# A change to a kernel

A Trainium2 kernel in Tile. Each change is traced through the code before it is run; then its result is given, and at the end why.

## The inputs

From the reference program:

~~~python
kernel_name = 'mk_adj_preln_d2_adj_64_eb52b3'
_drawn_inputs = setup_inputs
def setup_inputs(seed: int = 0):
    np.random.seed(seed)
    _w = jnp.asarray
    def _rec_inputs():
        import jax
        import jax.numpy as jnp
        _gk = jax.random.key(seed)
        x = -0.006082 + 1.001 * jax.random.normal(jax.random.fold_in(_gk, 1), (128, 128, 64), jnp.float32)
        _a = jax.random.bernoulli(jax.random.fold_in(_gk, 2), 0.0625, (128, 128, 128))
        _a = jnp.logical_or(_a, jnp.swapaxes(_a, -1, -2))
        _a = jnp.logical_or(_a, jnp.eye(128, dtype=bool))
        _af = _a.astype(jnp.float32)
        _af = _af * jax.random.uniform(jax.random.fold_in(_gk, 3), (128, 128, 128), jnp.float32, 0.05, 4.42607)
        adj = _af
        return x, adj
    x, adj = _rec_inputs()
    def _L0_gnn_setup():
        import jax, jax.numpy as jnp
        import numpy as np
        key = jax.random.key(seed)
        ks = jax.random.split(key, 6)
        B, N, F, H, O = (2, 512, 64, 192, 64)
        x = jax.random.normal(ks[0], (B, N, F), dtype=jnp.float32)
        adj = jax.random.normal(ks[1], (B, N, N), dtype=jnp.float32)
        W1 = jax.random.normal(ks[2], (2 * F, H), dtype=jnp.float32) * (1.0 / np.sqrt(2 * F))
        b1 = jax.random.normal(ks[3], (H,), dtype=jnp.float32) * 0.02
        W2 = jax.random.normal(ks[4], (H, O), dtype=jnp.float32) * (1.0 / np.sqrt(H))
        b2 = jax.random.normal(ks[5], (O,), dtype=jnp.float32) * 0.02
        return {'x': x, 'adj': adj, 'W1': W1, 'b1': b1, 'W2': W2, 'b2': b2}
    _L0_gnn_all = _L0_gnn_setup()
    _L0_gnn_in = {k: v for k, v in _L0_gnn_all.items() if k in ('W1', 'b1', 'W2', 'b2', )}
    del _L0_gnn_all
    def _L1_gnn_setup():
        import jax, jax.numpy as jnp
        import numpy as np
        B, N, F_IN, F_OUT = (32, 2048, 64, 64)
        key = jax.random.key(seed)
        k1, k2, k3 = jax.random.split(key, 3)
        vertices = jax.random.normal(k1, (B, N, F_IN), dtype=jnp.float32)
        g_mat = jax.random.uniform(k2, (B, N, N), dtype=jnp.float32)
        W = jax.random.normal(k3, (F_OUT, F_IN), dtype=jnp.float32) * (1.0 / np.sqrt(F_IN))
        return {'vertices': vertices, 'g_mat': g_mat, 'W': W}
    _L1_gnn_all = _L1_gnn_setup()
    _L1_gnn_in = {k: v for k, v in _L1_gnn_all.items() if k in ('W', )}
    del _L1_gnn_all
    return {
        "x": x,
        "adj": adj,
        "L0_gnn_W1": _L0_gnn_in["W1"],
        "L0_gnn_b1": _L0_gnn_in["b1"],
        "L0_gnn_W2": _L0_gnn_in["W2"],
        "L0_gnn_b2": _L0_gnn_in["b2"],
        "L1_gnn_W": _L1_gnn_in["W"],
    }
def setup_inputs(seed=0):
    import zlib
    import numpy as np
    out = dict(_drawn_inputs(seed))
    spreads = {}
    factors = {}
    for name, (base, spread) in spreads.items():
        noise = np.random.default_rng([zlib.crc32(name.encode()), seed]).standard_normal(out[name].shape)
        drawn = base * np.exp(spread * noise) if base else spread * noise
        out[name] = jnp.asarray(drawn.astype(out[name].dtype))
    for name, factor in factors.items():
        out[name] = (out[name] * factor).astype(out[name].dtype)
    return out
~~~

## The kernel

This version passes the check below. Parts that the changes do not touch are left out, as marked.

~~~python
from contextlib import ExitStack
import concourse.bass as bass
import concourse.tile as tile
from concourse import mybir
from concourse.masks import make_identity, make_upper_triangular
from concourse._compat import with_exitstack
F32 = mybir.dt.float32
F16 = mybir.dt.float16
BF16 = mybir.dt.bfloat16
I32 = mybir.dt.int32
AF = mybir.ActivationFunctionType
ALU = mybir.AluOpType
AX = mybir.AxisListType
PSUM = bass.MemoryType.PSUM
DRAM = bass.MemoryType.DRAM
P = 128
F = 64
H = 192
O = 64
# ... lines 20 to 30 stand in the diff
OV0 = 1024.0
@with_exitstack
def tile_kernel(ctx: ExitStack, tc: tile.TileContext, x, adj, W1, b1, W2, b2, W, out):
# ... lines 34 to 41 stand in the diff
    pz = pctx.enter_context(tc.tile_pool(name="pz", bufs=3, space=PSUM))
    px = pctx.enter_context(tc.tile_pool(name="px", bufs=2, space=PSUM))
    def ct(shape, dt, name):
        return const.tile(shape, dt, tag=name, name=name)
    prep_ctx = ExitStack()
    prep = prep_ctx.enter_context(tc.tile_pool(name="prep", bufs=1))
    def pt_(shape, dt, name):
        return prep.tile(shape, dt, tag=name, name=name)
    def misc(shape, dt, name):
        return px.tile(shape, dt, tag="px", name=name)
    ident = ct([P, P], F32, "ident")
    make_identity(nc, ident)
    ident16 = ct([P, P], F16, "ident16")
    nc.vector.tensor_copy(ident16, ident)
    tri = ct([P, P], F16, "tri")
    make_upper_triangular(nc, tri, 1.0, diag=True)
    nc.vector.memset(tri[0:64, 64:128], 0.0)
    nc.vector.scalar_tensor_tensor(tri, ident, POS0, tri, ALU.mult, ALU.add)
    half = ct([P, 2], F16, "half")
# ... lines 61 to 63 left out
    iop = ct([P, 1], F32, "iop")
    nc.gpsimd.iota(iop, [[0, 1]], base=0, channel_multiplier=1, allow_small_or_imprecise_dtypes=True)
    ec = ct([P, 32], F16, "ec")
    nc.gpsimd.iota(ec, [[1, 32]], base=int(OV0 + POS0) + CAP + 1, channel_multiplier=0, allow_small_or_imprecise_dtypes=True)
    eps = ct([P, 1], F32, "eps")
    nc.gpsimd.memset(eps, EPS)
    w1 = pt_([P, H], F32, "w1")
    wa = pt_([P, H], F32, "wa")
    wb = pt_([P, H], F32, "wb")
    b1b = pt_([P, H], F32, "b1b")
    b2b = pt_([P, O], F32, "b2b")
    w2a = ct([P, O], F32, "w2a")
    w2b = ct([P, P], F32, "w2b")
    wl = pt_([P, P], F32, "wl")
    wlt = ct([P, P], F32, "wlt")
# ... lines 79 to 81 left out
    nc.scalar.dma_start(b1b, b1.unsqueeze(0).to_broadcast([P, H]))
# ... lines 83 to 106 left out
    nc.vector.tensor_copy(si[:, H:], si[:, P:H])
    pc = misc([P, 2, P], F32, "pc")
    nc.tensor.transpose(pc[:, 0, :], si[:, 0:P], ident)
    nc.tensor.transpose(pc[:, 1, :], si[:, P:], ident)
    sic = pt_([P, 2], F32, "sic")
    nc.vector.tensor_copy(sic, pc[:, :, 0])
    nc.vector.tensor_scalar(w2a, w2a, sic[:, 0:1], None, ALU.mult)
    nc.vector.tensor_scalar(w2b, w2b, sic[:, 1:2], None, ALU.mult)
    pw = misc([P, P], F32, "pw")
    nc.tensor.transpose(pw, wl, ident)
    nc.vector.tensor_copy(wlt, pw)
    def split2(hi, lo, src):
        nc.vector.tensor_copy(hi, src)
        nc.vector.tensor_tensor(lo, src, hi, ALU.subtract)
    wA = ct([P, 2, H], F16, "wA")
    wC = ct([P, 2, H], F16, "wC")
    nc.vector.tensor_tensor(wa, wa, wb, ALU.add)
    nc.vector.tensor_tensor(wa, wa, sc, ALU.mult)
    split2(wA[:, 0, :], wA[:, 1, :], wa)
    nc.vector.scalar_tensor_tensor(wb, wb, -1.0, sc, ALU.mult, ALU.mult)
    split2(wC[:, 0, :], wC[:, 1, :], wb)
    nc.vector.tensor_tensor(b1b, b1b, sc, ALU.mult)
    bh = pt_([P, 2, H], F16, "bh")
    split2(bh[:, 0, :], bh[:, 1, :], b1b)
    bpat = pt_([P, H], F16, "bpat")
    nc.vector.tensor_scalar(bpat, bh[:, 0, :], ident[:, 2 * RB : 2 * RB + 1], None, ALU.mult)
    nc.vector.scalar_tensor_tensor(
        bpat, bh[:, 1, :], ident[:, 2 * RB + 1 : 2 * RB + 2], bpat, ALU.mult, ALU.add
# ... lines 135 to 138 left out
    nc.vector.tensor_tensor(b2r, b2b, b2h[:, 0, :], ALU.subtract)
    nc.vector.tensor_copy(b2h[:, 1, :], b2r)
    nc.vector.tensor_tensor(b2r, b2r, b2h[:, 1, :], ALU.subtract)
    nc.vector.tensor_copy(b2h[:, 2, :], b2r)
    b2p = ct([P, O], BF16, "b2p")
    nc.vector.tensor_scalar(b2p, b2h[:, 0, :], ident[:, 0:1], None, ALU.mult)
    for i in (1, 2):
        nc.vector.scalar_tensor_tensor(
# ... lines 147 to 166 stand in the diff
        AS.append(t)
    pat = pt_([P, P], F16, "pat")
    ones2 = pt_([P, 1], F32, "ones2")
    nc.vector.tensor_tensor(
        ones2, ident[:, 2 * RB : 2 * RB + 1], ident[:, 2 * RB + 1 : 2 * RB + 2], ALU.add
    )
    for c0, n in BLK:
        nc.vector.tensor_tensor(pat[:, c0 : c0 + n], ident[:, 0:n], ident[:, RB : RB + n], ALU.add)
    nc.vector.tensor_scalar(pat, pat, ones2, None, ALU.add)
    seg_at, seg_e = [], []
    at = e = 0
    for c, w in SEGS:
        seg_at.append(at)
        seg_e.append(e)
        at += c * w
        e += c
# ... lines 183 to 205 stand in the diff
        nc.vector.tensor_scalar(room[:, 0:w], room[:, 0:w], float(c), None, ALU.add)
    prep_ctx.close()
    flagD = tc.dram_tile([1, B], F32, name="flagD")
# ... lines 209 to 215 stand in the diff
        g = t * G + i * HG
        nc.sync.dma_start(d["adj", i], adj[g : g + HG].rearrange("b j k -> j b k"))
    def s0_adjt(t, i):
        d = groups[t]
        a = sp.tile([P, HG, P], F32, tag="adjT", name=f"adjT{t}_{i}", bufs=2)
        pt = misc([P, HG, P], F32, f"pt{t}_{i}")
        for q in range(HG):
# ... lines 223 to 230 stand in the diff
    def s0_w(t, i):
        d = groups[t]
        w = sp.tile([P, HG, P], F16, tag="Ws", name=f"Ws{t}_{i}", bufs=2)
        pt = misc([P, HG, P], F32, f"pW{t}_{i}")
        for q in range(HG):
            nc.tensor.matmul(pt[:, q, :], d["maskT", i][:, q, :], tri, start=True, stop=True)
# ... lines 237 to 244 stand in the diff
        for q in range(HG):
# ... lines 246 to 252 stand in the diff
        nc.vector.tensor_scalar(T, X, float(CAP), float(CAP), ALU.max, ALU.subtract)
        nc.vector.tensor_scalar(C, X, float(CAP), None, ALU.min)
        b["f"] = sp.tile([P, sb], F16, tag="f", name=f"f{n}", bufs=2)
        nc.vector.tensor_scalar(b["f"], T[:, :, 0], OV0, None, ALU.add)
        o = sp.tile([P, sb], F32, tag="o", name=f"o{n}", bufs=1)
        nc.vector.tensor_tensor(o, T[:, :, 0], T[:, :, 1], ALU.add)
        k1 = sp.tile([P, sb], F32, tag="k1", name=f"k1{n}", bufs=1)
        nc.vector.scalar_tensor_tensor(k1, C[:, :, 0], 16.0, C[:, :, 1], ALU.mult, ALU.add)
        nc.vector.scalar_tensor_tensor(k1, o, 256.0, k1, ALU.mult, ALU.add)
        key = sp.tile([P, sb], F32, tag="key", name=f"key{n}", bufs=1)
        nc.vector.tensor_scalar(key, k1, 128.0, iop, ALU.mult, ALU.add)
        pk = misc([sb, P], F32, f"pk{n}")
        nc.tensor.transpose(pk, key, ident)
        b["ks"] = sp.tile([sb, P], F32, tag="ks", name=f"ks{n}", bufs=1)
        nc.vector.tensor_copy(b["ks"], pk)
        b["st"] = sp.tile([sb, P], F32, tag="st", name=f"st{n}", bufs=1)
    def s0_sort(n, i):
        b = batches[n]
        s = b["st"][:, 8 * i : 8 * i + 8]
        nc.vector.max(out=s, in_=b["ks"])
        if i < P // 8 - 1:
            nc.vector.match_replace(
# ... lines 275 to 310 stand in the diff
            b["jD"][i * G : (i + 1) * G, :]
            .rearrange("g r -> (g r)")
            .unsqueeze(0)
            .to_broadcast([P, G * P]),
        )
        d["W"] = sp.tile([P, G, P], F16, tag="W", name=f"W{t}", bufs=2)
# ... lines 317 to 329 stand in the diff
        nc.scalar.activation(d["permT"][:, i * HG : (i + 1) * HG, :], pt, AF.Copy)
    def norm(src, name):
        shape = [P, G, F]
        sm = sp.tile([P, G], F32, tag="sm", name=f"sm{name}")
        nc.vector.tensor_reduce(sm, src, AX.X, ALU.add)
        mean = sp.tile([P, G], F32, tag="mean", name=f"mean{name}")
        nc.vector.tensor_scalar(mean, sm, 1.0 / F, None, ALU.mult)
# ... lines 337 to 343 stand in the diff
        nc.scalar.activation(sd, vs, AF.Sqrt, bias=eps, scale=1.0 / F)
        rs = sp.tile([P, G], F32, tag="rs", name=f"rs{name}")
        nc.vector.reciprocal(rs, sd)
        xn = sp.tile(shape, F32, tag="xn", name=f"xn{name}", bufs=1)
        nc.gpsimd.tensor_tensor(xn, xc, rs.unsqueeze(2).to_broadcast(shape), ALU.mult)
# ... lines 349 to 355 stand in the diff
        xn = norm(d["x"], f"a{t}")
        d["hp"] = sp.tile([P, G, 2, F], F16, tag="hp", name=f"hp{t}", bufs=1)
        nc.scalar.activation(d["hp"][:, :, 0, :], xn, AF.Relu)
# ... lines 359 to 426 stand in the diff
        nc.vector.tensor_scalar(ov[:, :, 64:128], d["W"][:, :, 64:128], thr, None, ALU.is_ge)
        nc.vector.tensor_tensor(
            ov[:, :, 64:128],
            ov[:, :, 64:128],
            b["f"][:, i * G : (i + 1) * G].unsqueeze(2).to_broadcast([P, G, 64]),
            ALU.mult,
        )
        d["WT"] = sp.tile([P, G, P], F16, tag="WT", name=f"WT{t}", bufs=2)
# ... lines 435 to 467 stand in the diff
            if c * w * HG > 200 or c == 1:
# ... lines 469 to 475 stand in the diff
                    )
# ... lines 477 to 506 stand in the diff
                for (c, w), at in zip(SEGS, seg_at):
                    k = min(w, r0 + n) - r0
                    if k <= 0:
                        continue
                    if k == w and c * w == k * c and r0 == 0:
                        if run is None:
                            run = [at, at + c * w]
                        else:
                            run[1] = at + c * w
                    else:
                        todo.append((at, c, w, k))
                for at, c, w, k in todo:
# ... lines 519 to 529 stand in the diff
        n = max(len(o) for o in ops_list)
        for i in range(n):
            for ops in ops_list:
                if i < len(ops):
                    o, l, r, st = ops[i]
                    nc.tensor.matmul(o, l, r, start=st, stop=i == len(ops) - 1)
    def bank(unit, b):
        t, hf, u = unit["id"]
        z = pz.tile([P, 2, 512], F32, tag="z", name=f"z{t}_{hf}_{u}_{b}")
        if u < 2:
            for i in range(2):
                emit([gather(t, hf, b, z[:, i, :], slice(0, P), 2 * u + i, 0, P)])
        else:
            for i in range(2):
                emit(
                    [
                        gather(t, hf, b, z[:, i, :], slice(0, 64), 2 * i, P, 64),
# ... lines 547 to 554 stand in the diff
            acc = unit[b - 2].rearrange("p g d r -> p (g d r)")
            nc.vector.scalar_tensor_tensor(
                acc, z.rearrange("p g c -> p (g c)"), 0.0, acc, ALU.max, ALU.add
            )
        else:
            acc = unit[0]
            for (c, w), at in zip(SEGS, seg_at):
                zz = z[:, :, at : at + c * w]
                if c == 1:
                    ac = acc[:, :, 0, 0:w]
                    nc.vector.scalar_tensor_tensor(ac, zz, 0.0, ac, ALU.max, ALU.add)
                else:
                    ac = acc[:, :, 0 :: 4 // c, 0:w]
                    nc.vector.scalar_tensor_tensor(
                        ac, zz.rearrange("p g (c w) -> p g c w", c=c), 0.0, ac, ALU.max, ALU.add
                    )
    def fold(unit):
# ... lines 572 to 580 stand in the diff
            g = hf * HG + 2 * u
            dst = d["F0"][:, g : g + 2, :]
        else:
# ... lines 584 to 591 stand in the diff
            b["gD"][i * G : (i + 1) * G, :]
            .rearrange("g r -> (g r)")
# ... lines 594 to 601 stand in the diff
        d = groups[t]
        py = misc([P, G // 2, P], F32, f"py{t}")
        f0 = d["F0"].rearrange("p (q i) r -> p q i r", i=2)
        dd = d["D"].rearrange("p (q i) r -> p q i r", i=2)
        for i in range(2):
            s = slice(i * 64, (i + 1) * 64)
            nc.tensor.matmul(py[s], b2p[0:3, :], dd[:, :, i, :], start=True, stop=False)
            nc.tensor.matmul(py[s], w2a, f0[:, :, i, :], start=False, stop=False)
        nc.tensor.matmul(py, w2b, d["F1"], start=False, stop=True)
        d["yT"] = sp.tile([P, G // 2, P], F32, tag="yT", name=f"yT{t}", bufs=1)
        nc.scalar.activation(d["yT"], py, AF.Copy)
    def s4_yr(t):
        d = groups[t]
        py = misc([P, G // 2, P], F32, f"pyr{t}")
# ... lines 616 to 622 stand in the diff
        nc.scalar.activation(y[:, 1, :], r, AF.Copy)
        nc.gpsimd.tensor_tensor(y[:, 2, :], r, y[:, 1, :], ALU.subtract)
        d["y3"] = y
    def s4_x1(t):
        d = groups[t]
        pu = misc([P, G, F], F32, f"pu{t}")
        for g in range(G):
            for p in range(3):
                nc.tensor.matmul(
                    pu[:, g, :],
                    d["permT"][:, g, :],
                    d["y3"][:, p, g * 64 : (g + 1) * 64],
# ... lines 635 to 647 stand in the diff
        for g in range(G):
            s = slice((g % 2) * F, (g % 2 + 1) * F)
# ... lines 650 to 663 stand in the diff
            d["x1"].rearrange("p g f -> p (g f)"),
            ALU.add,
        )
        nc.sync.dma_start(out[t * G : (t + 1) * G].rearrange("b n o -> n b o"), ot)
    def S0A(t):
        L = []
        for i in range(2):
            L.append(lambda i=i: s0_load(t, i))
            L.append(lambda i=i: s0_adjt(t, i))
            L.append(lambda i=i: s0_w(t, i))
            L.append(lambda i=i: s0_x(t, i))
        return L
    def S0B(n):
        L = [lambda: s0_key(n)]
# ... lines 678 to 700 stand in the diff
        L.append(lambda: s2_tail(t, hf))
# ... lines 702 to 746 stand in the diff
                for i, f in enumerate(l):
                    merged.append(((i + 0.5) / n, f))
            merged.sort(key=lambda a: a[0])
            merged = [f for _, f in merged]
            steps = []
            for u in range(3):
                unit = {"id": (t, hf, u)}
                steps.append((bank, unit, 0))
                if prev is not None:
                    steps.append((bank, prev, 4))
                    steps.append((fold, prev))
                for b in range(1, 4):
                    steps.append((bank, unit, b))
                prev = unit
            done = 0
            for i, s in enumerate(steps):
# ... lines 763 to 769 left out
    for f in S4(NGR - 1):
# ... lines 771 to 778 left out
    flf = ft([1, B], "flf")
    nc.sync.dma_start(flf, flagD)
    fli = ft([1, B], "fli", I32)
    nc.vector.tensor_scalar(fli, flf, 0.0, None, ALU.max)
    tot = ft([1, 1], "tot", I32)
    nc.vector.tensor_reduce(tot, fli, AX.X, ALU.max)
    def dense_norm(src, h):
# ... lines 786 to 788 left out
        xc = ft([P, F], "xc")
        nc.vector.tensor_scalar(xc, src, sm, None, ALU.subtract)
        sq = ft([P, F], "sq")
# ... lines 792 to 799 left out
    def dense(g):
        xt = ft([P, F], "xt")
        nc.sync.dma_start(xt, x[bass.ds(g, 1)].rearrange("a n f -> n (a f)"))
        at = ft([P, P], "at")
# ... lines 804 to 821 left out
        hT = ft([F, P], "hT")
# ... lines 823 to 847 left out
        s1 = ft([F, P], "s1")
        nc.vector.tensor_copy(s0, hm0)
        nc.vector.tensor_copy(s1, hm1)
        py = pf.tile([P, P], F32, tag="pa", name="fb_py")
# ... lines 852 to 854 left out
        x1 = ft([P, F], "x1")
        nc.vector.tensor_tensor(x1, py[:, 0:O], xt, ALU.add)
        h2 = ft([P, F], "h2")
        dense_norm(x1, h2)
        pg = pf.tile([P, P], F32, tag="pa", name="fb_pg")
        nc.tensor.matmul(pg[0:F, :], h2, atT, start=True, stop=True)
        ag = ft([F, P], "ag")
        nc.vector.tensor_copy(ag, pg[0:F, :])
        po = pf.tile([P, P], F32, tag="pa", name="fb_po")
        nc.tensor.matmul(po[:, 0:O], ag, wlt[0:F, 0:F], start=True, stop=True)
        ot = ft([P, F], "ot")
        nc.vector.tensor_tensor(ot, po[:, 0:O], x1, ALU.add)
        nc.sync.dma_start(out[bass.ds(g, 1)].rearrange("a n f -> n (a f)"), ot)
    any_over = nc.values_load(tot[0:1, 0:1], min_val=0, max_val=P)
    with tc.If(any_over > 0):
        with tc.For_i(0, B, 1) as g:
# ... lines 871 to 875 left out
def kernel(**inputs):
    import numpy as _np
    import concourse.bacc as _bacc
    import concourse.tile as _tile
# ... lines 880 to 882 left out
    arrays, args = {}, []
    for name in _INS:
        a = _np.ascontiguousarray(inputs[name])
        arrays[f"in_{name}_dram"] = a
        args.append(nc.dram_tensor(f"in_{name}_dram", a.shape, _mybir.dt.from_np(a.dtype), kind="ExternalInput").ap())
    for i, (shape, dtype) in enumerate(_OUTS):
        dt = _mybir.dt.from_np(_np.dtype(dtype))
        args.append(nc.dram_tensor(f"out_{i}_dram", shape, dt, kind="ExternalOutput").ap())
    with _tile.TileContext(nc) as tc:
        tile_kernel(tc, *args)
    r = _run(nc, [arrays], core_ids=[0])
    got = tuple(r.results[0][f"out_{i}_dram"] for i in range(len(_OUTS)))
    return got[0]
~~~

## The check

Each version is built for the chip and then run in the instruction-level simulator with its race detector on. The run must end, and the outputs must be finite and agree with the reference within bounds. A version can fail by a data race, a semaphore race, a deadlock, NaN or inf, wrong values, a read of memory that it has not written, or a refusal by the build. The simulator fills memory that was never written with NaN and refuses most reads of bytes that still belong to an earlier tile. Tile gives a tile its slot at its first write; tiles of one tag take their slots in the order in which the code first writes them, while other ready work may be reordered; a deadlock over slots is found when the kernel is built. The race detector takes semaphore waits and drains, with what follows from them, as order. Queue order serves between TensorE's matmuls and transposes, except in the row-tile case below; on another engine it does not order a compute instruction's write after an earlier compute instruction's read, whatever the distance. It also counts as data races, when nothing orders them, two engines on one PSUM bank and 32-partition quadrant, reads included; two matmuls from different row tiles of one tiling mode into one bank and quadrant; and two Pool instructions in which different Q7 cores both read or both write the same 16 partitions, the cores being counted from each operand's start partition. A wait on an engine's compute instruction covers its earlier compute instructions. Most reads of SBUF or PSUM bytes last written under another tensor's name are refused, padding included.

## Change 1, to the kernel above

~~~diff
--- before.py
+++ after.py
@@ -20,11 +20,12 @@
 EPS = 1e-5
 G = 8
 HG = 4
-SB = 32
+FIRST = 32
+ACT3 = (2,)
 CAP = 8
 RB = 47
 BLK = ((0, 47), (47, 47), (94, 34))
-SEGS = ((1, 108), (1, 94), (2, 74), (2, 40), (2, 20), (4, 8), (4, 2))
+SEGS = ((2, 106), (2, 72), (2, 38), (2, 20), (4, 8), (4, 2))
 NT = 512
 NEG = -32768.0
 POS0 = 256.0
@@ -34,8 +35,12 @@
     nc = tc.nc
     B = x.shape[0]
     NGR = B // G
-    sb = min(SB, B)
-    GPB = sb // G
+    NH = 2 * NGR
+    sizes = [min(FIRST, B)]
+    if B > FIRST:
+        sizes.append(B - FIRST)
+    first = [sum(sizes[:n]) // G for n in range(len(sizes))]
+    batch_of = [n for n, z in enumerate(sizes) for _ in range(z // G)]
     const = ctx.enter_context(tc.tile_pool(name="const", bufs=1))
     dr = ctx.enter_context(tc.tile_pool(name="dr", bufs=2, space=DRAM))
     pctx = ctx.enter_context(ExitStack())
@@ -147,20 +152,20 @@
             b2p, b2h[:, i, :], ident[:, i : i + 1], b2p, ALU.mult, ALU.add
         )
     AS = []
-    for i in range(2):
-        t = ct([P, G, 3, H], F16, f"AS{i}")
-        nc.gpsimd.memset(t, 0.0)
+    for i in range(3):
+        t = ct([P, HG, 3, H], F16, f"AS{i}")
+        nc.gpsimd.memset(t[0:64], 0.0)
         nc.scalar.activation(
             t[64:96],
-            bpat[64:96, :].unsqueeze(1).unsqueeze(1).to_broadcast([32, G, 3, H]),
+            bpat[64:96, :].unsqueeze(1).unsqueeze(1).to_broadcast([32, HG, 3, H]),
             AF.Copy,
         )
         nc.scalar.activation(
             t[96:128],
-            ident[96:128, 96 + i * G : 96 + (i + 1) * G]
+            ident[96:128, 96 + i * HG : 96 + (i + 1) * HG]
             .unsqueeze(2)
             .unsqueeze(2)
-            .to_broadcast([32, G, 3, H]),
+            .to_broadcast([32, HG, 3, H]),
             AF.Copy,
             scale=NEG,
         )
@@ -183,23 +188,21 @@
     NE = e
     assert at <= NT
     NTU = at
+    NM = 2 * CAP * P
     MA = []
     for i in range(2):
-        t = ct([P, 2, CAP, P], F16, f"MAm{i}")
+        t = ct([P, NM + NT], F16, f"MA{i}")
         nc.vector.tensor_copy(
-            t.rearrange("p a b r -> p (a b) r"), pat.unsqueeze(1).to_broadcast([P, 2 * CAP, P])
+            t[:, 0:NM].rearrange("p (a r) -> p a r", r=P),
+            pat.unsqueeze(1).to_broadcast([P, 2 * CAP, P]),
         )
-        u = ct([P, NT], F16, f"MAt{i}")
-        nc.vector.memset(u, 0.0)
+        u = t[:, NM:]
         for (c, w), a in zip(SEGS, seg_at):
             nc.vector.tensor_copy(
                 u[:, a : a + c * w].rearrange("p (c w) -> p c w", c=c),
                 pat[:, 0:w].unsqueeze(1).to_broadcast([P, c, w]),
             )
-        MA.append((t, u))
-    CSR = [ct([P, 3, P], F16, f"cs{i}") for i in range(2)]
-    for t in CSR:
-        nc.vector.memset(t, 0.0)
+        MA.append((t[:, 0:NM].rearrange("p (a e r) -> p a e r", a=2, e=CAP), u, t))
     room = ct([P, P], F16, "room")
     nc.vector.memset(room, 0.0)
     for c, w in SEGS:
@@ -209,7 +212,7 @@
     work = ctx.enter_context(ExitStack())
     sp = work.enter_context(tc.tile_pool(name="sp", bufs=2))
     groups = [dict() for _ in range(NGR)]
-    batches = [dict() for _ in range(NGR // GPB)]
+    batches = [dict() for _ in sizes]
     def s0_load(t, i):
         d = groups[t]
         d["adj", i] = sp.tile([P, HG, P], F32, tag="adj", name=f"adj{t}_{i}", bufs=2)
@@ -223,8 +226,8 @@
             nc.tensor.transpose(pt[:, q, :], d["adj", i][:, q, :], ident)
         nc.scalar.activation(a, pt, AF.Copy)
         if i == 0:
-            d["adjD"] = dr.tile([P, G, P], F32, tag="adjD", name=f"adjD{t}", bufs=10)
-            d["WD"] = dr.tile([P, G, P], F16, tag="WD", name=f"WD{t}", bufs=10)
+            d["adjD"] = dr.tile([P, G, P], F32, tag="adjD", name=f"adjD{t}", bufs=NGR)
+            d["WD"] = dr.tile([P, G, P], F16, tag="WD", name=f"WD{t}", bufs=NGR)
         nc.sync.dma_start(d["adjD"][:, i * HG : (i + 1) * HG, :], a)
         d["maskT", i] = sp.tile([P, HG, P], F16, tag="maskT", name=f"maskT{t}_{i}", bufs=2)
         nc.vector.tensor_scalar(d["maskT", i], a, 0.0, None, ALU.is_gt)
@@ -237,8 +240,9 @@
         nc.scalar.activation(w, pt, AF.Copy)
         nc.sync.dma_start(d["WD"][:, i * HG : (i + 1) * HG, :], w)
     def s0_x(t, i):
-        d, b = groups[t], batches[t // GPB]
-        k = t % GPB
+        n = batch_of[t]
+        d, b, sb = groups[t], batches[n], sizes[n]
+        k = t - first[n]
         if k == 0 and i == 0:
             b["X"] = sp.tile([P, sb, 2], F32, tag="X", name=f"X{t}", bufs=2)
         pt = misc([P, HG, 2], F32, f"pX{t}_{i}")
@@ -246,7 +250,7 @@
             nc.tensor.matmul(pt[:, q, :], d["maskT", i][:, q, :], half, start=True, stop=True)
         nc.vector.tensor_copy(b["X"][:, k * G + i * HG : k * G + (i + 1) * HG, :], pt)
     def s0_key(n):
-        b = batches[n]
+        b, sb = batches[n], sizes[n]
         X = b["X"]
         T = sp.tile([P, sb, 2], F32, tag="T", name=f"T{n}", bufs=1)
         C = sp.tile([P, sb, 2], F32, tag="C", name=f"C{n}", bufs=1)
@@ -275,36 +279,63 @@
                 out=b["ks"], in_to_replace=s, in_values=b["ks"], imm_value=-1.0
             )
     def s0_dec(n):
-        b = batches[n]
+        b, sb = batches[n], sizes[n]
         ki = sp.tile([sb, P], I32, tag="ki", name=f"ki{n}", bufs=1)
         nc.vector.tensor_copy(ki, b["st"])
-        di = sp.tile([sb, 4, P], I32, tag="di", name=f"di{n}", bufs=1)
+        di = sp.tile([sb, 4, P], I32, tag="jb", name=f"di{n}", bufs=1)
         nc.vector.tensor_scalar(di[:, 0, :], ki, 127, None, ALU.bitwise_and)
-        nc.vector.tensor_scalar(
-            di[:, 1, :], ki, 7, 15, ALU.logical_shift_right, ALU.bitwise_and
-        )
-        nc.vector.tensor_scalar(
-            di[:, 2, :], ki, 11, 15, ALU.logical_shift_right, ALU.bitwise_and
-        )
+        for i, sh in ((1, 11), (2, 7)):
+            nc.vector.tensor_scalar(
+                di[:, i, :], ki, sh, 15, ALU.logical_shift_right, ALU.bitwise_and
+            )
         nc.vector.tensor_scalar(di[:, 3, :], ki, 15, None, ALU.logical_shift_right)
-        df = sp.tile([sb, 4, P], F16, tag="df", name=f"df{n}", bufs=2)
+        df = sp.tile([sb, 4, P], F16, tag="df", name=f"df{n}", bufs=1)
         nc.vector.tensor_copy(df, di)
         b["df"] = df
+        b["jD"] = dr.tile([sb, P], F16, tag="jD", name=f"jD{n}", bufs=2)
+        nc.sync.dma_start(b["jD"], df[:, 0, :])
+    def s0_ind(n, i):
+        b, sb = batches[n], sizes[n]
+        df = b["df"]
+        if i == 0:
+            b["ind"] = sp.tile([sb, NM + NT], F16, tag="ind", name=f"ind{n}", bufs=1)
+            if NTU < NT:
+                nc.vector.memset(b["ind"][:, NM + NTU :], 0.0)
+        m = b["ind"][:, 0:NM].rearrange("p (a e r) -> p a e r", a=2, e=CAP)
+        u = b["ind"][:, NM:]
+        if i < CAP // 2:
+            for e in (2 * i, 2 * i + 1):
+                nc.vector.tensor_scalar(m[:, :, e, :], df[:, 1:3, :], float(e), None, ALU.is_le)
+        else:
+            i -= CAP // 2
+            (c, w), a, e = SEGS[i], seg_at[i], seg_e[i]
+            for k in range(c):
+                nc.vector.tensor_scalar(
+                    u[:, a + k * w : a + (k + 1) * w],
+                    df[:, 3, 0:w],
+                    float(e + k),
+                    None,
+                    ALU.is_le,
+                )
+    def s0_end(n):
+        b, sb = batches[n], sizes[n]
+        df = b["df"]
+        b["iD"] = dr.tile([sb, NM + NT], F16, tag="iD", name=f"iD{n}", bufs=2)
+        nc.sync.dma_start(b["iD"], b["ind"])
+        dg = sp.tile([sb, P], BF16, tag="dg", name=f"dg{n}", bufs=1)
+        nc.vector.tensor_tensor(dg, df[:, 1, :], df[:, 2, :], ALU.add)
+        nc.vector.tensor_tensor(dg, dg, df[:, 3, :], ALU.add)
+        b["gD"] = dr.tile([sb, P], BF16, tag="gD", name=f"gD{n}", bufs=2)
+        nc.sync.dma_start(b["gD"], dg)
         over = sp.tile([sb, P], F16, tag="over", name=f"over{n}", bufs=1)
         nc.vector.tensor_tensor(over, df[:, 3, :], room[0:sb, :], ALU.subtract)
         fl = sp.tile([sb, 1], F32, tag="fl", name=f"fl{n}", bufs=1)
         nc.vector.tensor_reduce(fl, over, AX.X, ALU.max)
-        nc.sync.dma_start(flagD[:, n * sb : (n + 1) * sb].rearrange("o g -> g o"), fl)
-        dg = sp.tile([sb, P], BF16, tag="dg", name=f"dg{n}", bufs=1)
-        nc.vector.tensor_tensor(dg, df[:, 1, :], df[:, 2, :], ALU.add)
-        nc.vector.tensor_tensor(dg, dg, df[:, 3, :], ALU.add)
-        b["jD"] = dr.tile([sb, P], F16, tag="jD", name=f"jD{n}", bufs=2)
-        b["gD"] = dr.tile([sb, P], BF16, tag="gD", name=f"gD{n}", bufs=2)
-        nc.sync.dma_start(b["jD"], df[:, 0, :])
-        nc.sync.dma_start(b["gD"], dg)
+        g0 = first[n] * G
+        nc.sync.dma_start(flagD[:, g0 : g0 + sb].rearrange("o g -> g o"), fl)
     def s1_perm(t):
-        d, b = groups[t], batches[t // GPB]
-        i = t % GPB
+        d, b = groups[t], batches[batch_of[t]]
+        i = t - first[batch_of[t]]
         jb = sp.tile([P, G, P], F16, tag="jb", name=f"jb{t}", bufs=1)
         nc.sync.dma_start(
             jb.rearrange("p g r -> p (g r)"),
@@ -317,13 +348,10 @@
         nc.sync.dma_start(d["W"], d["WD"])
         d["perm"] = sp.tile([P, G, P], F16, tag="perm", name=f"perm{t}", bufs=2)
         nc.vector.tensor_scalar(d["perm"], jb, iop, None, ALU.is_equal)
-        d["cs"] = CSR[t % 2]
-        r0 = 96 + (t % 2) * G
-        nc.sync.dma_start(d["cs"][r0 : r0 + G, :, :], b["df"][i * G : (i + 1) * G, 1:4, :])
     def s1_permt(t, i):
         d = groups[t]
         if i == 0:
-            d["permT"] = sp.tile([P, G, P], BF16, tag="permT", name=f"permT{t}", bufs=3)
+            d["permT"] = sp.tile([P, G, P], BF16, tag="permT", name=f"permT{t}", bufs=2)
         pt = misc([P, HG, P], F16, f"pp{t}_{i}")
         for q in range(HG):
             nc.tensor.transpose(pt[:, q, :], d["perm"][:, i * HG + q, :], ident16)
@@ -337,7 +365,7 @@
         xc = sp.tile(shape, F32, tag="xc", name=f"xc{name}", bufs=1)
         nc.gpsimd.tensor_tensor(xc, src, mean.unsqueeze(2).to_broadcast(shape), ALU.subtract)
         sq = sp.tile(shape, F32, tag="sq", name=f"sq{name}", bufs=1)
-        nc.gpsimd.tensor_tensor(sq, xc, xc, ALU.mult)
+        nc.scalar.activation(sq, xc, AF.Square)
         vs = sp.tile([P, G], F32, tag="vs", name=f"vs{name}")
         nc.vector.tensor_reduce(vs, sq, AX.X, ALU.add)
         sd = sp.tile([P, G], F32, tag="sd", name=f"sd{name}")
@@ -349,7 +377,7 @@
         return xn
     def s1_load(t):
         d = groups[t]
-        d["x"] = sp.tile([P, G, F], F32, tag="x", name=f"x{t}", bufs=2)
+        d["x"] = sp.tile([P, G, F], F32, tag="x", name=f"x{t}", bufs=1)
         nc.sync.dma_start(d["x"], x[t * G : (t + 1) * G].rearrange("b n f -> n b f"))
     def s1_norm(t):
         d = groups[t]
@@ -359,68 +387,53 @@
         nc.vector.scalar_tensor_tensor(
             d["hp"][:, :, 1, :], xn, 0.0, d["hp"][:, :, 0, :], ALU.max, ALU.subtract
         )
-    def s1_ht(t, q):
+    def s1_ht(t, hf, q):
         d = groups[t]
         if q == 0:
-            d["hT"] = sp.tile([P, G, 2, P], F16, tag="hT", name=f"hT{t}", bufs=1)
-        pt = misc([P, 2, 2, P], F32, f"ph{t}_{q}")
+            d["hT", hf] = sp.tile([P, HG, 2, P], F16, tag="hT", name=f"hT{t}_{hf}", bufs=2)
+        pt = misc([P, 2, 2, P], F32, f"ph{t}_{hf}_{q}")
         for i in range(2):
-            g = 2 * q + i
+            g = hf * HG + 2 * q + i
             l = d["hp"][:, g, :, :].rearrange("p a f -> p (a f)")
             nc.tensor.matmul(pt[:, i, 0, :], l, ident16, start=True, stop=True)
             nc.tensor.matmul(pt[:, i, 1, :], l, d["perm"][:, g, :], start=True, stop=True)
-        nc.scalar.activation(d["hT"][:, 2 * q : 2 * q + 2, :, :], pt, AF.Copy)
-    def s1_ac(t, g):
-        d = groups[t]
-        if g == 0:
-            d["pC"] = sp.tile([P, G, 2, H], F16, tag="pC", name=f"pC{t}", bufs=2)
-        if g % HG == 0:
-            d["pA"] = sp.tile([P, HG, 2, H], F16, tag="pA", name=f"pA{t}_{g}", bufs=2)
-        pp = misc([P, 2, H], F32, f"pac{t}_{g}")
+        nc.scalar.activation(d["hT", hf][:, 2 * q : 2 * q + 2, :, :], pt, AF.Copy)
+    def s1_ac(t, hf, q):
+        d = groups[t]
+        if q == 0:
+            d["pt", hf] = sp.tile([P, HG, 2, 2, H], F16, tag="pt", name=f"pt{t}_{hf}", bufs=3)
+        o = d["pt", hf][:, q]
+        pp = misc([P, 2, H], F32, f"pac{t}_{hf}_{q}")
         for i, w in ((0, wC), (1, wA)):
             for p in range(2):
                 nc.tensor.matmul(
-                    pp[:, 1 - i, :], d["hT"][:, g, i, :], w[:, p, :], start=p == 0, stop=p == 1
+                    pp[:, i, :], d["hT", hf][:, q, i, :], w[:, p, :], start=p == 0, stop=p == 1
                 )
-        for j, q in ((0, d["pA"][:, g % HG]), (1, d["pC"][:, g])):
-            nc.scalar.activation(q[:, 0, :], pp[:, j, :], AF.Copy)
-            nc.vector.tensor_tensor(q[:, 1, :], pp[:, j, :], q[:, 0, :], ALU.subtract)
-    def s1_stack(t, i):
-        d = groups[t]
-        s = slice(i * HG, (i + 1) * HG)
-        if i == 0:
-            d["CS"] = sp.tile([P, G, 2, H], F16, tag="CS", name=f"CS{t}", bufs=2)
+        nc.scalar.activation(o[:, 0], pp, AF.Copy)
+        nc.vector.tensor_tensor(o[:, 1], pp, o[:, 0], ALU.subtract)
+    def s1_stack(t, hf):
+        d, b = groups[t], batches[batch_of[t]]
+        hh = 2 * t + hf
+        src = d["pt", hf]
+        cs = d["CS", hf] = sp.tile([P, HG, 2, H], F16, tag="CS", name=f"CS{t}_{hf}", bufs=3)
         for p in range(2):
             for kb in range(2):
                 nc.sync.dma_start(
-                    d["CS"][p * 64 : (p + 1) * 64, s, kb, :],
-                    d["pC"][kb * 64 : (kb + 1) * 64, s, p, :],
+                    cs[p * 64 : (p + 1) * 64, :, kb, :], src[kb * 64 : (kb + 1) * 64, :, p, 0, :]
                 )
-            for b, (r0, n) in enumerate(BLK):
+            for i, (r0, n) in enumerate(BLK):
                 nc.sync.dma_start(
-                    AS[t % 2][p * RB : p * RB + n, s, b, :], d["pA"][r0 : r0 + n, :, p, :]
+                    AS[hh % 3][p * RB : p * RB + n, :, i, :], src[r0 : r0 + n, :, p, 1, :]
                 )
-    def s1_invalid(t):
-        d = groups[t]
-        m, u = MA[t % 2]
-        s = slice(96, 128)
-        for kb in range(2):
-            for e in range(CAP):
-                nc.vector.tensor_scalar(
-                    m[s, kb, e, :], d["cs"][s, 1 - kb, :], float(e), None, ALU.is_le
-                )
-        for (c, w), a, e in zip(SEGS, seg_at, seg_e):
-            for i in range(c):
-                nc.vector.tensor_scalar(
-                    u[s, a + i * w : a + (i + 1) * w],
-                    d["cs"][s, 2, 0:w],
-                    float(e + i),
-                    None,
-                    ALU.is_le,
-                )
+    def s1_silence(t, hf):
+        b = batches[batch_of[t]]
+        hh = 2 * t + hf
+        g0 = (t - first[batch_of[t]]) * G + hf * HG
+        r0 = 96 + (hh % 3) * HG
+        nc.sync.dma_start(MA[hh % 2][2][r0 : r0 + HG, :], b["iD"][g0 : g0 + HG, :])
     def s2_wt(t):
-        d, b = groups[t], batches[t // GPB]
-        i = t % GPB
+        d, b = groups[t], batches[batch_of[t]]
+        i = t - first[batch_of[t]]
         ov = sp.tile([P, G, P], F16, tag="ov", name=f"ov{t}", bufs=1)
         thr = POS0 + CAP + 1
         nc.vector.tensor_scalar(ov[:, :, 0:64], d["W"][:, :, 0:64], thr, OV0, ALU.is_ge, ALU.mult)
@@ -435,33 +448,34 @@
         nc.vector.tensor_tensor(d["WT"], ov, d["W"], ALU.add)
     def s2_pos(t, hf, q):
         d = groups[t]
-        g = hf * HG + q
         if q == 0:
-            d["pm", hf] = sp.tile([P, HG, 3, P], F16, tag="pm", name=f"pm{t}_{hf}", bufs=1)
-        pt = misc([P, 3, P], F32, f"pm{t}_{g}")
-        for kb in range(2):
-            for p in range(2):
-                nc.tensor.matmul(
-                    pt[p * 64 : (p + 1) * 64, kb, :],
-                    d["W"][:, g, kb * 64 : (kb + 1) * 64],
-                    d["perm"][:, g, :],
-                    start=True,
-                    stop=True,
-                )
-        nc.tensor.matmul(pt[:, 2, :], d["WT"][:, g, :], d["perm"][:, g, :], start=True, stop=True)
-        nc.scalar.activation(d["pm", hf][:, q, :, :], pt, AF.Copy)
+            d["pn", hf] = sp.tile([P, HG, 2, P], F16, tag="pn", name=f"pn{t}_{hf}", bufs=1)
+        pt = misc([P, 2, 2, P], F32, f"pm{t}_{hf}_{q}")
+        for i in range(2):
+            g = hf * HG + 2 * q + i
+            nc.tensor.matmul(pt[:, i, 0, :], d["W"][:, g, :], d["perm"][:, g, :], start=True, stop=True)
+            nc.tensor.matmul(pt[:, i, 1, :], d["WT"][:, g, :], d["perm"][:, g, :], start=True, stop=True)
+        nc.scalar.activation(d["pn", hf][:, 2 * q : 2 * q + 2, :, :], pt, AF.Copy)
+        if q == 1:
+            d["pm", hf] = sp.tile([P, 2, HG, P], F16, tag="pm", name=f"pm{t}_{hf}", bufs=2)
+            for kb in range(2):
+                for p in range(2):
+                    nc.sync.dma_start(
+                        d["pm", hf][p * 64 : (p + 1) * 64, kb, :, :],
+                        d["pn", hf][kb * 64 : (kb + 1) * 64, :, 0, :],
+                    )
     def s2_main(t, hf, b):
         d = groups[t]
         kb, dh = b // 2, b % 2
-        o = sp.tile([P, 4, HG, P], F16, tag="OH", name=f"OH{t}_{hf}_{b}", bufs=6)
+        o = sp.tile([P, 4, HG, P], F16, tag="OH", name=f"OH{t}_{hf}_{b}", bufs=9)
         d["OH", hf, b] = o
         for i in range(4):
             nc.vector.tensor_scalar(
-                o[:, i], d["pm", hf][:, :, kb, :], POS0 + 4 * dh + i + 1, None, ALU.is_equal
+                o[:, i], d["pm", hf][:, kb, :, :], POS0 + 4 * dh + i + 1, None, ALU.is_equal
             )
     def s2_tail(t, hf):
         d = groups[t]
-        o = sp.tile([P, HG, NT], F16, tag="OH", name=f"OH{t}_{hf}_4", bufs=6)
+        o = sp.tile([P, HG, NT], F16, tag="OH", name=f"OH{t}_{hf}_4", bufs=9)
         d["OH", hf, 4] = o
         v = OV0 + POS0 + CAP + 1
         for (c, w), a, e in zip(SEGS, seg_at, seg_e):
@@ -469,7 +483,7 @@
                 for i in range(c):
                     nc.vector.tensor_scalar(
                         o[:, :, a + i * w : a + (i + 1) * w],
-                        d["pm", hf][:, :, 2, 0:w],
+                        d["pn", hf][:, :, 1, 0:w],
                         v + e + i,
                         None,
                         ALU.is_equal,
@@ -477,30 +491,29 @@
             else:
                 nc.vector.tensor_tensor(
                     o[:, :, a : a + c * w].rearrange("p g (c w) -> p g c w", c=c),
-                    d["pm", hf][:, :, 2, 0:w].unsqueeze(2).to_broadcast([P, HG, c, w]),
+                    d["pn", hf][:, :, 1, 0:w].unsqueeze(2).to_broadcast([P, HG, c, w]),
                     ec[:, e : e + c].unsqueeze(1).unsqueeze(3).to_broadcast([P, HG, c, w]),
                     ALU.is_equal,
                 )
     def gather(t, hf, b, zt, part, gi, h0, hn):
         d = groups[t]
-        g = hf * HG + gi
         hs = slice(h0, h0 + hn)
         ops = []
-        m, u = MA[t % 2]
-        a = AS[t % 2]
+        m, u, _ = MA[(2 * t + hf) % 2]
+        a = AS[(2 * t + hf) % 3]
         if b < 4:
             kb, dh = b // 2, b % 2
             o = d["OH", hf, b]
-            ops.append((zt[part], d["CS"][:, g, kb, hs], o[:, :, gi, :], True))
+            ops.append((zt[part], d["CS", hf][:, gi, kb, hs], o[:, :, gi, :], True))
             zv = zt[part].rearrange("p (d r) -> p d r", d=4)
             for bi, (r0, n) in enumerate(BLK):
                 ops.append(
-                    (zv[:, :, r0 : r0 + n], a[:, g, bi, hs], m[:, kb, 4 * dh : 4 * dh + 4, r0 : r0 + n], False)
+                    (zv[:, :, r0 : r0 + n], a[:, gi, bi, hs], m[:, kb, 4 * dh : 4 * dh + 4, r0 : r0 + n], False)
                 )
         else:
             o = d["OH", hf, 4]
             for p in range(2):
-                ops.append((zt[part][:, 0:NTU], d["pC"][:, g, p, hs], o[:, gi, 0:NTU], p == 0))
+                ops.append((zt[part][:, 0:NTU], d["pt", hf][:, gi, p, 0, hs], o[:, gi, 0:NTU], p == 0))
             for bi, (r0, n) in enumerate(BLK):
                 run = None
                 todo = []
@@ -519,11 +532,11 @@
                     zz = zt[part][:, at : at + c * w].rearrange("p (c w) -> p c w", c=c)
                     uu = u[:, at : at + c * w].rearrange("p (c w) -> p c w", c=c)
                     ops.append(
-                        (zz[:, :, r0 : r0 + k], a[:, g, bi, hs], uu[:, :, r0 : r0 + k], False)
+                        (zz[:, :, r0 : r0 + k], a[:, gi, bi, hs], uu[:, :, r0 : r0 + k], False)
                     )
                 if run is not None:
                     ops.append(
-                        (zt[part][:, run[0] : run[1]], a[:, g, bi, hs], u[:, run[0] : run[1]], False)
+                        (zt[part][:, run[0] : run[1]], a[:, gi, bi, hs], u[:, run[0] : run[1]], False)
                     )
         return ops
     def emit(ops_list):
@@ -547,8 +560,10 @@
                         gather(t, hf, b, z[:, i, :], slice(64, P), 2 * i + 1, P, 64),
                     ]
                 )
-        if b < 2:
-            acc = sp.tile([P, 2, 4, P], F32, tag=f"acc{b}", name=f"acc{b}_{t}_{hf}_{u}", bufs=2)
+        if b < 2 or (b == 2 and u in ACT3):
+            acc = sp.tile(
+                [P, 2, 4, P], F32, tag=f"acc{b}", name=f"acc{b}_{t}_{hf}_{u}", bufs=3 if b < 2 else 1
+            )
             unit[b] = acc
             nc.scalar.activation(acc.rearrange("p g d r -> p (g d r)"), z.rearrange("p g c -> p (g c)"), AF.Relu)
         elif b < 4:
@@ -572,9 +587,11 @@
         t, hf, u = unit["id"]
         d = groups[t]
         if "F0" not in d:
-            d["F0"] = sp.tile([P, G, P], F32, tag="F0", name=f"F0_{t}", bufs=2)
-            d["F1"] = sp.tile([P, G // 2, P], F32, tag="F1", name=f"F1_{t}", bufs=2)
+            d["F0"] = sp.tile([P, G, P], F32, tag="F0", name=f"F0_{t}", bufs=1)
+            d["F1"] = sp.tile([P, G // 2, P], F32, tag="F1", name=f"F1_{t}", bufs=1)
         a, b = unit[0], unit[1]
+        if 2 in unit:
+            nc.gpsimd.tensor_tensor(b, b, unit[2], ALU.add)
         nc.gpsimd.tensor_tensor(a, a, b, ALU.add)
         nc.gpsimd.tensor_tensor(b[:, :, 0:2, :], a[:, :, 0:2, :], a[:, :, 2:4, :], ALU.add)
         if u < 2:
@@ -584,8 +601,8 @@
             dst = d["F1"][:, 2 * hf : 2 * hf + 2, :]
         nc.gpsimd.tensor_tensor(dst, b[:, :, 0, :], b[:, :, 1, :], ALU.add)
     def s4_load(t):
-        d, b = groups[t], batches[t // GPB]
-        i = t % GPB
+        d, b = groups[t], batches[batch_of[t]]
+        i = t - first[batch_of[t]]
         d["D"] = sp.tile([3, G, P], BF16, tag="D", name=f"D{t}", bufs=1)
         nc.sync.dma_start(
             d["D"].rearrange("p g r -> p (g r)"),
@@ -594,8 +611,8 @@
             .unsqueeze(0)
             .to_broadcast([3, G * P]),
         )
-        d["xr"] = sp.tile([P, G, F], F32, tag="xr", name=f"xr{t}", bufs=1)
-        nc.sync.dma_start(d["xr"], x[t * G : (t + 1) * G].rearrange("b n f -> n b f"))
+        d["x1"] = sp.tile([P, G, F], F32, tag="x1", name=f"x1{t}", bufs=2)
+        nc.sync.dma_start(d["x1"], x[t * G : (t + 1) * G].rearrange("b n f -> n b f"))
         d["adjL"] = sp.tile([P, G, P], F32, tag="adjL", name=f"adjL{t}", bufs=1)
         nc.sync.dma_start(d["adjL"], d["adjD"])
     def s4_y(t):
@@ -616,7 +633,7 @@
         for q in range(G // 2):
             nc.tensor.transpose(py[:, q, :], d["yT"][:, q, :], ident)
         y = sp.tile([P, 3, 512], BF16, tag="y3", name=f"y3{t}", bufs=1)
-        r = sp.tile([P, 512], F32, tag="yres", name=f"yres{t}", bufs=1)
+        r = sp.tile([P, 512], F32, tag="sq", name=f"yres{t}", bufs=1)
         pf = py.rearrange("p q r -> p (q r)")
         nc.scalar.activation(y[:, 0, :], pf, AF.Copy)
         nc.vector.tensor_tensor(r, pf, y[:, 0, :], ALU.subtract)
@@ -635,13 +652,12 @@
                     start=p == 0,
                     stop=p == 2,
                 )
-        d["x1"] = sp.tile([P, G, F], F32, tag="x1", name=f"x1{t}", bufs=2)
-        nc.vector.tensor_tensor(d["x1"], pu, d["xr"], ALU.add)
+        nc.vector.tensor_tensor(d["x1"], pu, d["x1"], ALU.add)
     def s4_norm(t):
         d = groups[t]
         xn = norm(d["x1"], f"b{t}")
-        d["h2"] = sp.tile([P, G, F], F32, tag="h2", name=f"h2{t}", bufs=1)
-        nc.scalar.activation(d["h2"], xn, AF.Relu)
+        nc.scalar.activation(xn, xn, AF.Relu)
+        d["h2"] = xn
     def s4_agg(t):
         d = groups[t]
         pg = misc([P, G // 2, P], F32, f"pg{t}")
@@ -650,14 +666,14 @@
             nc.tensor.matmul(
                 pg[s, g // 2, :], d["h2"][:, g, :], d["adjL"][:, g, :], start=True, stop=True
             )
-        d["ag"] = sp.tile([P, G // 2, P], F32, tag="ag", name=f"ag{t}", bufs=1)
+        d["ag"] = sp.tile([P, G // 2, P], F32, tag="yT", name=f"ag{t}", bufs=1)
         nc.scalar.activation(d["ag"], pg, AF.Copy)
     def s4_out(t):
         d = groups[t]
         po = misc([P, G // 2, P], F32, f"po{t}")
         for q in range(G // 2):
             nc.tensor.matmul(po[:, q, :], d["ag"][:, q, :], wlt, start=True, stop=True)
-        ot = sp.tile([P, G, F], F32, tag="ot", name=f"ot{t}", bufs=1)
+        ot = d["x1"]
         nc.vector.tensor_tensor(
             ot.rearrange("p g f -> p (g f)"),
             po.rearrange("p q r -> p (q r)"),
@@ -678,23 +694,30 @@
         for i in range(P // 8):
             L.append(lambda i=i: s0_sort(n, i))
         L.append(lambda: s0_dec(n))
+        for i in range(CAP // 2 + len(SEGS)):
+            L.append(lambda i=i: s0_ind(n, i))
+        L.append(lambda: s0_end(n))
         return L
-    def S1(t):
-        L = [lambda: (s1_load(t), s1_perm(t)), lambda: s1_norm(t)]
-        for q in range(G // 2):
-            L.append(lambda q=q: s1_ht(t, q))
-        for g in range(G):
-            L.append(lambda g=g: s1_ac(t, g))
-            if g % HG == HG - 1:
-                L.append(lambda i=g // HG: s1_stack(t, i))
-        L.append(lambda: s1_invalid(t))
-        for i in range(2):
-            L.append(lambda i=i: s1_permt(t, i))
-        L.append(lambda: s2_wt(t))
+    def S1A(t):
+        return [
+            lambda: s1_load(t),
+            lambda: s1_perm(t),
+            lambda: s1_norm(t),
+            lambda: s2_wt(t),
+            lambda: s1_permt(t, 0),
+            lambda: s1_permt(t, 1),
+        ]
+    def S1B(t, hf):
+        L = []
+        for q in range(HG // 2):
+            L.append(lambda q=q: s1_ht(t, hf, q))
+        for q in range(HG):
+            L.append(lambda q=q: s1_ac(t, hf, q))
+        L.append(lambda: s1_stack(t, hf))
         return L
     def S2(t, hf):
-        L = []
-        for q in range(HG):
+        L = [lambda: s1_silence(t, hf)]
+        for q in range(HG // 2):
             L.append(lambda q=q: s2_pos(t, hf, q))
         for b in range(4):
             L.append(lambda b=b: s2_main(t, hf, b))
@@ -702,45 +725,43 @@
         return L
     def S4(t):
         return [lambda f=f: f(t) for f in (s4_load, s4_y, s4_yr, s4_x1, s4_norm, s4_agg, s4_out)]
-    for i in range(GPB):
-        for f in S0A(i):
+    def run(L):
+        for f in L:
             f()
-    for f in S0B(0):
-        f()
-    for f in S1(0):
-        f()
-    for f in S2(0, 0):
-        f()
+    for i in range(sizes[0] // G):
+        run(S0A(i))
+    run(S0B(0))
+    run(S1A(0))
+    run(S1B(0, 0))
+    run(S2(0, 0))
+    run(S1B(0, 1))
     if NGR > 1:
-        l = S1(1)
-        for f in l[: (len(l) + 1) // 2]:
-            f()
+        run(S1A(1))
+    plan = [[] for _ in range(NH)]
+    for hh in range(NH):
+        t, hf = divmod(hh, 2)
+        if hh + 1 < NH:
+            plan[hh].append(S2((hh + 1) // 2, (hh + 1) % 2))
+        if hh + 2 < NH:
+            plan[hh].append(S1B((hh + 2) // 2, (hh + 2) % 2))
+        if hf == 1 and t + 2 < NGR:
+            plan[hh].append(S1A(t + 2))
+        if t > 0:
+            l = S4(t - 1)
+            k = (len(l) + 1) // 2
+            plan[hh].append(l[:k] if hf == 0 else l[k:])
+    for n in range(1, len(sizes)):
+        h1 = 2 * first[n] - 4
+        h0 = max(0, 2 * first[n - 1] - 4 + 1) if n > 1 else 0
+        L = [f for t in range(first[n], first[n] + sizes[n] // G) for f in S0A(t)]
+        for i in range(h0, h1):
+            k0, k1 = ((j - h0) * len(L) // (h1 - h0) for j in (i, i + 1))
+            plan[i].append(L[k0:k1])
+        plan[h1].append(S0B(n))
     prev = None
-    carry = []
     for t in range(NGR):
         for hf in range(2):
-            hh = 2 * t + hf
-            bg = []
-            if t > 0:
-                l = S4(t - 1)
-                k = (len(l) + 1) // 2
-                bg.append(l[:k] if hf == 0 else l[k:])
-            nb = (t // GPB + 1)
-            if nb < len(batches):
-                p = hh - 2 * GPB * (nb - 1)
-                if p < GPB:
-                    bg.append(S0A(nb * GPB + p))
-                elif p == GPB:
-                    bg.append(S0B(nb))
-            if hf == 1 and t + 2 < NGR:
-                l = S1(t + 2)
-                bg.append(l[: (len(l) + 1) // 2])
-            elif hf == 0 and t + 1 < NGR:
-                l = S1(t + 1)
-                bg.append(l[(len(l) + 1) // 2 :])
-            nx = (t, 1) if hf == 0 else (t + 1, 0)
-            if nx[0] < NGR:
-                bg.append(S2(*nx))
+            bg = plan[2 * t + hf]
             merged = []
             for l in bg:
                 n = len(l)
~~~

### Trace

1. The diff in order.
- Constants: `SB` becomes `FIRST = 32`, `ACT3` is new, `SEGS` has six entries.
- Setup: `sizes`, `first`, `batch_of`, `NH`.
- `AS`: three tiles of `HG` graphs, memset only on rows 0 to 63.
- `MA`: one tile of `NM + NT` columns; `CSR` goes.
- `s0_*`: per-batch `sb`, DRAM `bufs=NGR`, `di` in tag `jb`, new `s0_ind` and `s0_end` with `ind`, `iD`.
- `s1_perm` loses `cs`; `permT` goes from `bufs=3` to `bufs=2`; `sq` moves to ScalarE; `x` has one buffer.
- `s1_ht`, `s1_ac`, `s1_stack` go per half; `s1_silence` replaces `s1_invalid`.
- `s2_pos` is split into `pn` and `pm`; `OH` has 9 buffers.
- `gather`, `bank`, `fold` take new indices and an `acc2`; `F0`, `F1` drop to one buffer.
- `s4_*`: `x1` in place, `yres` in tag `sq`, `h2` is `xn`, `ag` in tag `yT`.
- The schedule is rebuilt as `plan`.

2. Segments and batches. The widths give 212 + 144 + 76 + 40 + 32 + 8 = 512, so `NTU == NT`, the skipped memset of `ind` leaves no hole, and dropping the memset of `u` leaves none either. With B = 128, NGR = 16, `sizes = [32, 96]`, `first = [0, 4]`. In `gather`, r0 = 0 starts the run at w = 38 (column 356) and extends it to 512, contiguous. Closed.

3. Does `AS` still have every row written? Rows 0 to 63 come from the memset, 64 to 95 from `bpat`, 96 to 127 from `ident`. The stack DMA fills rows 0 to 93 at most, while rows 94 and 95 keep the bias. Tile i carries NEG at rows 96 + 4i to 99 + 4i, and `r0 = 96 + (hh % 3) * HG` agrees. Other rows of `MA` meet zero weights and were initialised from `pat`. Closed.

4. Are the decoded fields swapped? `k1` is C0 * 16 + C1 and the key multiplies by 128, so shift 11 gives C0 and shift 7 gives C1. The old code read `cs[1 - kb]`, that is C0 for kb = 0. The new `df[:, 1:3, :]` puts C0 at index 0. Consistent.

5. `s1_ac`: `pp[:, 0]` is the wC product and `pp[:, 1]` the wA product. The stack takes index 0 for `CS` and 1 for `AS`, and `gather` reads `pt[..., p, 0, hs]`. In `s2_pos`, output partition kb * 64 + k goes by DMA to both partition halves of `pm[:, kb]`, as the two old matmuls placed it. Each PSUM tile is 2 KiB, one bank, in `s1_ac` and `s2_pos`; the second `start=True` clears bits, not data, as the Trainium skill's page on PSUM says, and no group stays open across it. Closed.

6. SBUF space. `const`: 1024 (identities, tri), 160 small, 1280 (w2a, w2b, wlt), 1536 (wA, wC), 128, 13824 (`AS`), 10240 (`MA`), 512 (`room`) = 28704. `sp`: S0 tags 27136; W, perm, permT 12288; xc, sq, xn 6144; x, hp 4096; hT 4096; pt 18432; CS 9216; ov, WT 6144; pn, pm 6144; OH 36864; acc 28672; F0, F1 6144; D, x1, adjL 10240; yT, y3 5120; small 352 = 181088. The sum is 209792 against about 208 KiB. It fits on the printed lines; left-out lines could add to `const`.

7. Shared tags. `di` [sb, 4, P] I32 and `jb` are both 2048 B, each fully written before it is read. `yres` precedes `sq` of the same S4, and `yT` is transposed away before `ag`. `xn` as `h2` lives until `s4_agg`. `s1_norm(t+2)` stands between `s4_norm` (0.167) and `s4_agg` (0.5) at 0.417, so its `xn` waits for the aggregation. No PSUM tile between them needs that `xn`, so the aggregation can go ahead. Closed.

8. Does `permT` with two buffers suffice? Its writer is `nc.scalar.activation(d["permT"][:, i * HG ...], pt, AF.Copy)` in `s1_permt`. Its only reader is `s4_x1`, via `d["permT"][:, g, :]`. Before the main loop `run(S1A(0))` and `run(S1A(1))` write permT0 and permT1, taking both slots.

9. First trips of `plan`. At hh = 0 there is no S1A and no S4. At hh = 1, hf = 1, t = 0, so `plan[1]` gets `S1A(2)`. `if t > 0` is false, so no S4 is there. S4(0) appears at hh = 2, where k = 4 gives load, y, yr, x1. Hence `s1_permt(2, 0)` and `s1_permt(2, 1)` come in the code before `s4_x1(0)`, while permT0 and permT1 are both still live. permT2 can get a slot only after `s4_x1(0)`.

10. Can `s4_x1(0)` overtake, as in step 7? `s1_permt` first takes `pt = misc(...)`, tag `px` with `bufs=2`. `pp2_0` is written by transposes into one slot and can be released only after its copy into permT2, which has no slot. `pp2_1` takes the other slot, and its copy also targets permT2. Both `px` slots are then held.

11. `s4_y(0)` needs `py0`, `s4_yr(0)` needs `pyr0`, `s4_x1(0)` needs `pu0`, all in tag `px` and all first written after `pp2_1` in the code. Tiles of one tag keep that order, so none can be brought forward. The cycle is: permT2 waits for `s4_x1(0)`, that for `py0`, `py0` for `pp2_0` or `pp2_1`, those for permT2. No reordering of other ready work breaks it. A middle trip has the same form: at hh = 2t + 1, permT(t) and permT(t+1) are live and S4(t) is at hh = 2t + 2. With three buffers permT(t+2) would have had its slot.

12. Other places, briefly. `perm` and `W` have two buffers, but their last readers for t, `s2_pos(t, 1)` and the earlier steps, lie at hh = 2t or before, ahead of S1A(t+2). `hp` with one buffer: `s1_ht(t+1, 1)` at 0.071 and 0.214 precedes `s1_norm(t+2)` at 0.417. `F0` with one buffer makes the fold of the next group wait for `s4_y`, which also needs the blocked `px`.

13. Weighing. Values, initialisation and operand rules close on the printed lines, and space closes narrowly. The circular wait between `permT` and `px` follows from the tag orders on every schedule and would be met when the kernel is built. The expected result is a slot deadlock around `s1_permt(2, …)`.

Verdict before the run: it deadlocks (chance of passing: 4 in 100).

### Result

The version deadlocked.

~~~text
DeadlockException: Deadlock detected!
Tile adjL1_3083 (needed by I-3084, InstDMACopy from kernel.py::617) is waiting for a slot of tag 'adjL' of pool 'sp' (bufs=1); all of that tag's slots are held by adjL0_1911.
Tile x12_4000 (needed by I-4001, InstDMACopy from kernel.py::615) is waiting for a slot of tag 'x1' of pool 'sp' (bufs=2); all of that tag's slots are held by x10_1909, x11_3081.
Tile x4_3561 (needed by I-3562, InstDMACopy from kernel.py::381) is waiting for a slot of tag 'x' of pool 'sp' (bufs=1); all of that tag's slots are held by x3_2466.
Tile W3_2551 (needed by I-2552, InstDMACopy from kernel.py::348) is waiting for a slot of tag 'W' of pool 'sp' (bufs=2); all of that tag's slots are held by W1_739, W2_1399.
Tile D1_3079 (needed by I-3080, InstDMACopy from kernel.py::607) is waiting for a slot of tag 'D' of pool 'sp' (bufs=1); all of that tag's slots are held by D0_1907.
Tile perm3_2553 (needed by I-2554, InstTensorScalarPtr from kernel.py::350) is waiting for a slot of tag 'perm' of pool 'sp' (bufs=2); all of that tag's slots are held by perm1_741, perm2_1401.
Tile permT2_1678 (needed by I-1684, InstActivation from kernel.py::358) is waiting for a slot of tag 'permT' of pool 'sp' (bufs=2); all of that tag's slots are held by permT0_567, permT1_768.
Tile pW9_1_1810 (needed by I-1811, InstMatmult from kernel.py::239) is waiting for a slot of tag 'px' of pool 'px' (bufs=2); all of that tag's slots are held by pp2_0_1679, pp2_1_1764.
Tile F0_1_2069 (needed by I-2073, InstTensorTensor from kernel.py::602) is waiting for a slot of tag 'F0' of pool 'sp' (bufs=1); all of that tag's slots are held by F0_0_946.
Tile adj11_0_2011 (needed by I-2012, InstDMACopy from kernel.py::220) is waiting for a slot of tag 'adj' of pool 'sp' (bufs=2); all of that tag's slots are held by adj10_0_1834, adj10_1_1937.
If the tiles on a line above must be live at the same time, raise bufs= for their tag or give some of them another tag.
[cut]
~~~

## Trying a fix

Steps 8 to 11 found it: `permT2_1678` waits on `permT0_567` and `permT1_768`, while `pp2_0_1679` and `pp2_1_1764` hold both `px` slots. Only `s4_x1(0)` frees permT0. `s1_permt` must follow that reader; moving it into `S1B(t, 1)` keeps `bufs=2` and adds no space.

~~~diff
--- before.py
+++ after.py
@@ -705,6 +705,4 @@
             lambda: s1_norm(t),
             lambda: s2_wt(t),
-            lambda: s1_permt(t, 0),
-            lambda: s1_permt(t, 1),
         ]
     def S1B(t, hf):
@@ -715,4 +713,7 @@
             L.append(lambda q=q: s1_ac(t, hf, q))
         L.append(lambda: s1_stack(t, hf))
+        if hf == 1:
+            for i in range(2):
+                L.append(lambda i=i: s1_permt(t, i))
         return L
     def S2(t, hf):
~~~

`s1_permt(t, i)` now stands in plan 2t - 1, after `s4_x1(t - 2)` in plan 2t - 2 and before `s4_x1(t)`. Two slots suffice, also for groups 0 and 1. `perm(t)` is still live. `S1A` shrinks to four entries, so `s1_norm` moves from 0.417 to 0.625, behind `s4_agg` at 0.5. Space is unchanged but narrow. A race that the deadlock hid remains the main risk. Chance of passing: 82 in 100.

The patched version passed the check.

The pass confirms that the later `s1_permt` breaks the cycle; the patched version was not run on a chip. The patch cures the fault and keeps `bufs=2`, but gives up preparing `permT` with `S1A`. For group 0, "now stands in plan 2t - 1" is false: `run(S1B(0, 1))` precedes the loop. "must follow that reader" is too strict as a general rule. It holds only while `permT` has two slots and `s1_permt` takes its PSUM tiles from tag `px`, which the chain to `s4_x1` also needs. Giving `permT` three slots again is another way, which was not tried. Neither hunk, nor the earlier aggregation, was tested alone.

## Why change 1 failed

The deciding rule, stated with the check, is that tiles of one tag are first written in code order and get their slots there, so S4's `px` tiles cannot pass those that `s1_permt` opened. Before the change `permT` had `bufs=3`, and `s1_permt` stood in the second half of `S1(t + 1)`, at hf 0 of trip t, where three tiles were live for three slots.

On a chip. The build stops while the instructions are being ordered, so no program exists and nothing reaches a chip.

The trace in hindsight. Steps 8 to 11 decided it, and the patched version passes with the writer moved. The message's waiter on `px` is pW9_1, which step 11 does not name.

Step 6 is false in one number: "512 (`room`)". The code has `room = ct([P, P], F16, "room")`, 128 × 2 = 256 bytes, so `const` is 28448, not 28704, and the total is 209536, not 209792. The finding that it fits stands, and the patched version, which adds no tile, was built and passed. Step 5's "Each PSUM tile is 2 KiB" is loose: `pp` in `s1_ac` holds 2 × 192 × 4 = 1536 bytes, still within one bank, so that step's finding stands too.

The message also shows F0_1 waiting for F0_0, as step 12 expected. The trace named no second independent fault, and the run of the patched version shows none.

To carry over. When a change cuts a tag's `bufs` or moves its writer earlier in a software pipeline, count the tiles live at the new write. If they exceed the slots, check whether the last reader of the oldest, or anything that it depends on, needs a later slot of a tag whose slots the blocked writer's inputs hold.
